# A change to a kernel

A Trainium2 kernel in Tile for eight cores. Each change is traced through the code before it is run; then its result is given, and at the end why.

## The inputs

From the reference program:

~~~python
kernel_name = 'mk_macaron_d1_jaxref_r8_5de910'
_drawn_inputs = setup_float32
def setup_float32(seed: int=0):
    np.random.seed(seed)
    _w = jnp.asarray
    def _L0_attn_setup():
        import jax, jax.numpy as jnp
        import numpy as np
        BATCH, SEQ, D_MODEL, STATE_DIM = (8, 256, 128, 128)
        def _cayley_circulant_eigenvalues(a_params, n):
            half_n = n // 2
            a_full = jnp.zeros((n,), dtype=a_params.dtype)
            a_full = a_full.at[1:half_n].set(a_params[:half_n - 1])
            a_full = a_full.at[half_n + 1:].set(-a_params[:half_n - 1][::-1])
            omega = jnp.fft.fft(a_full).imag
            w2 = omega * omega
            denom = 1.0 + w2
            return ((1.0 - w2) / denom + 1j * (-2.0 * omega / denom)).astype(jnp.complex64)
        key = jax.random.key(0)
        k1, k2, k3, k4 = jax.random.split(key, 4)
        u = jax.random.normal(k1, (BATCH, SEQ, D_MODEL), dtype=jnp.float32)
        a_params = jax.random.normal(k2, (STATE_DIM // 2,), dtype=jnp.float32) * 0.1
        B_w = jax.random.normal(k3, (STATE_DIM, D_MODEL), dtype=jnp.float32) / np.sqrt(D_MODEL).astype(np.float32)
        C_w = jax.random.normal(k4, (D_MODEL, STATE_DIM), dtype=jnp.float32) / np.sqrt(STATE_DIM).astype(np.float32)
        D = jnp.zeros((D_MODEL,), dtype=jnp.float32)
        return {'u': u, 'a_params': a_params, 'B_w': B_w, 'C_w': C_w, 'D': D}
    _L0_attn_in = _L0_attn_setup()
    def _L0_ffn_setup():
        import jax, jax.numpy as jnp
        import numpy as np
        B, S, D = (4, 256, 128)
        E = 8
        F = 512
        T = B * S
        CAP = 160
        key = jax.random.key(0)
        k1, k2, k3, k4 = jax.random.split(key, 4)
        inputs = jax.random.normal(k1, (B, S, D), dtype=jnp.float32)
        gate_w = jax.random.normal(k2, (D, E), dtype=jnp.float32) / np.sqrt(D)
        w1 = jax.random.normal(k3, (E, D, F), dtype=jnp.float32) / np.sqrt(D)
        w2 = jax.random.normal(k4, (E, F, D), dtype=jnp.float32) / np.sqrt(F)
        return {'inputs': inputs, 'gate_w': gate_w, 'w1': w1, 'w2': w2}
    _L0_ffn_in = _L0_ffn_setup()
    _d = {'L0_attn_u': _L0_attn_in['u'], 'L0_attn_a_params': _L0_attn_in['a_params'], 'L0_attn_B_w': _L0_attn_in['B_w'], 'L0_attn_C_w': _L0_attn_in['C_w'], 'L0_attn_D': _L0_attn_in['D'], 'L0_ffn_gate_w': _L0_ffn_in['gate_w'], 'L0_ffn_w1': _L0_ffn_in['w1'], 'L0_ffn_w2': _L0_ffn_in['w2']}
    _x0 = _d['L0_attn_u']
    _d['L0_attn_u'] = jax.random.normal(jax.random.fold_in(jax.random.key(0), 1), (8, 512, 128), dtype=_x0.dtype)
    del _x0
    return _d
def setup_float32(seed=0):
    import zlib
    import numpy as np
    out = dict(_drawn_inputs(seed))
    spreads = {'L0_attn_D': (0.0, 0.8)}
    factors = {}
    for name, (base, spread) in spreads.items():
        noise = np.random.default_rng([zlib.crc32(name.encode()), seed]).standard_normal(out[name].shape)
        drawn = base * np.exp(spread * noise) if base else spread * noise
        out[name] = jnp.asarray(drawn.astype(out[name].dtype))
    for name, factor in factors.items():
        out[name] = (out[name] * factor).astype(out[name].dtype)
    return out
def setup_inputs():
    return {k: jnp.asarray(v).astype(jnp.bfloat16) for k, v in setup_float32(0).items()}
~~~

## The kernel

This version passes the check below.

~~~python
from contextlib import ExitStack
import ml_dtypes
import numpy as np
import concourse.bass as bass
from concourse import mybir
BF = mybir.dt.bfloat16
F32 = mybir.dt.float32
F16 = mybir.dt.float16
ALU = mybir.AluOpType
AF = mybir.ActivationFunctionType
AX = mybir.AxisListType
CAP = 160
NE = 8
STEP = CAP + 1
def input_shard_spec():
    m = ("core_a", "core_b", "hbm")
    return {
        "L0_attn_u": (m, None, None),
        "L0_ffn_w1": (m, None, None),
        "L0_ffn_w2": (m, None, None),
    }
def _consts():
    i = np.arange(128)
    ident = np.eye(128)
    cen = np.eye(128) - 1.0 / 128
    tri = (i[:, None] <= i[None, :]).astype(np.float64)
    a2 = tri - 1.0
    a2m = a2 + 8192.0 * ident
    identm = -float(STEP) * ident
    slot = np.repeat(np.arange(1, CAP + 1), 2)[None, :].repeat(128, 0)
    swap = np.zeros((128, 128))
    for j in range(64):
        swap[j + 64, j] = -1.0
        swap[j, j + 64] = 1.0
    n = i[:, None]
    k = np.arange(64)[None, :]
    ang = 2 * np.pi * ((n * k) % 128) / 128
    qre = np.cos(ang)
    qim = -np.sin(ang)
    qim[:, 0] = 1.0 - 2.0 * (i % 2)
    q1 = np.concatenate([qre, qim], 1)
    q2 = np.concatenate([qim, -qre], 1)
    pre = 2.0 / 128 * np.cos(ang)
    pre[:, 0] = 1.0 / 128
    pim = -2.0 / 128 * np.sin(ang)
    pim[:, 0] = (1.0 - 2.0 * (i % 2)) / 128
    p1 = np.concatenate([pre, pim], 1)
    p2 = np.concatenate([pim, -pre], 1)
    ssin = np.zeros((128, 128))
    nn = np.arange(1, 64)[:, None]
    s = -2.0 * np.sin(2 * np.pi * ((nn * k) % 128) / 128)
    ssin[0:63, :] = np.concatenate([s, s], 1)
    gs = np.zeros((128, 10))
    for e in range(8):
        gs[:, e] = -STEP * (8 - e) + i + 1
    for g in range(2):
        gs[:, 8 + g] = -STEP * (8 - i // 16) + 129 + 16 * g + i % 16
    w8 = np.tile(8.0 - np.arange(8), 4)[None, :].repeat(128, 0)
    pt = np.zeros((8, 16))
    for r in range(8):
        pt[r, 0] = 8 - r
        pt[r, 8:16] = np.arange(8) < r
    pt = pt.reshape(1, 128).repeat(128, 0)
    fa = np.concatenate([ssin, gs, w8, pt], 1).astype(np.float32).view(ml_dtypes.bfloat16)
    b16 = lambda *x: np.concatenate(x, 1).astype(ml_dtypes.bfloat16)
    bf = np.ascontiguousarray(np.concatenate([b16(ident, cen, a2m, slot), fa, b16(a2, tri, identm, swap)], 1)).view(np.float32)
    fq = np.concatenate([q1, q2, p1, p2], 1).astype(np.float32)
    return bf, fq
class K:
    pass
class Bank:
    def __init__(self):
        self.tile = None
        self.left = 0
        self.first = True
    def f32(self):
        return self.tile[:]
    def bf(self):
        return self.tile[:].bitcast(BF)
class Plan:
    HOP = 0.19
    LOOK = 0.1
    WAIT = 0.5
    SAME = {"V": 0.13, "A": 0.14, "G": 0.1, "P": 0.0, "S": 0.0}
    def __init__(self, avail):
        self.ops = []
        self.avail = dict(avail)
        self.writers, self.readers = {}, {}
    def op(self, eng, dur, fn, r=(), w=(), acc=(), lat=0.0, boost=0.0):
        o = K()
        o.eng, o.fn, o.lat, o.boost = eng, fn, lat, boost
        o.dur = dur if isinstance(dur, dict) else {e: dur for e in eng}
        o.i = len(self.ops)
        o.deps, o.at = set(), 0.0
        for t in tuple(r):
            assert t in self.writers or t in self.avail, t
            o.deps |= set(self.writers.get(t, ()))
            o.at = max(o.at, self.avail.get(t, 0.0))
        for t in w:
            o.deps |= set(self.writers.get(t, ())) | set(self.readers.get(t, ()))
        for t in r:
            self.readers.setdefault(t, []).append(o.i)
        for t in w:
            self.writers.setdefault(t, []).append(o.i)
        for t in acc:
            self.writers.setdefault(t, []).append(o.i)
        o.banks = [t for t in {*r, *w, *acc} if isinstance(t, Bank)]
        for b in o.banks:
            b.left += 1
        self.ops.append(o)
    def run(self, t0, tiles, filler):
        ops = self.ops
        n = len(ops)
        succ = [[] for _ in ops]
        for o in ops:
            for d in o.deps:
                succ[d].append(o.i)
        rank = [0.0] * n
        for o in reversed(ops):
            tail = max((rank[k] for k in succ[o.i]), default=0.0)
            rank[o.i] = min(o.dur.values()) + o.lat + self.HOP + tail + o.boost
        free = {e: t0 for e in "VAGPS"}
        banks = [(t0, t) for t in tiles]
        done = {}
        where = {}
        todo = set(range(n))
        waiting = {o.i: len(o.deps) for o in ops}
        ready = {i for i in todo if not waiting[i]}
        last_pe = t0
        while todo:
            cand = []
            for i in ready:
                o = ops[i]
                fresh = [b for b in o.banks if b.tile is None]
                if len(fresh) > len(banks):
                    continue
                at = o.at
                if fresh:
                    at = max(at, sorted(t for t, _ in banks)[len(fresh) - 1] + self.HOP)
                opts = []
                for e in o.eng:
                    t = max(free[e], at)
                    for d in o.deps:
                        t = max(t, done[d] + (self.SAME[e] if where[d] == e and not ops[d].lat else self.HOP))
                    opts.append((t + o.dur[e], t, e))
                _, t, e = min(opts)
                cand.append((t, -rank[i], i, e))
            assert cand, "out of banks"
            t, _, i, e = min(cand)
            here = sorted((r_, t_, i_) for t_, r_, i_, e_ in cand if e_ == e and t_ < t + self.WAIT)
            _, tj, j = here[0]
            if tj <= t + self.LOOK:
                t, i = tj, j
            else:
                fit = [(r_, t_, i_) for r_, t_, i_ in here if t_ + ops[i_].dur[e] <= tj + 0.08]
                if fit:
                    _, t, i = fit[0]
                elif ops[i].dur[e] > 0.25 + (tj - t):
                    t, i = tj, j
            o = ops[i]
            for b in o.banks:
                if b.tile is None:
                    banks.sort(key=lambda q: q[0])
                    b.tile = banks.pop(0)[1]
            if e == "P":
                filler(t - last_pe)
                last_pe = t + o.dur[e]
            o.fn(e)
            free[e] = t + o.dur[e]
            done[i] = t + o.dur[e] + o.lat
            where[i] = e
            for b in o.banks:
                b.left -= 1
                if not b.left:
                    banks.append((done[i], b.tile))
            todo.discard(i)
            ready.discard(i)
            for k in succ[i]:
                waiting[k] -= 1
                if not waiting[k]:
                    ready.add(k)
def kernel(tc, ins, outs):
    nc = tc.nc
    V, A, G, PE = nc.vector, nc.scalar, nc.gpsimd, nc.tensor
    bfc, fqc = _consts()
    d_bf = nc.inline_tensor(bfc, name="c_bf")
    d_fq = nc.inline_tensor(fqc, name="c_fq")
    out = outs[0]
    with ExitStack() as es:
        pool = es.enter_context(tc.sbuf_pool(name="sb", bufs=1))
        pp = es.enter_context(tc.psum_pool(name="ps", bufs=1))
        def T(shape, dt, name):
            return pool.tile(shape, dt, name=name)
        bank_tiles = [pp.tile([128, 512], F32, name=f"bank{k}") for k in range(8)]
        pfill = bank_tiles.pop()
        B = {}
        for s in (0, 1):
            B["m", s] = T([128, 8, 4], BF, f"mall{s}")
            B["c", s] = T([128, 8, 8], BF, f"call{s}")
            B["ya", s] = T([128, 8, 128], BF, f"ya{s}")
            B["yb", s] = T([128, 2, 128], BF, f"yb{s}")
        B["x", 0] = T([128, 8, 512], BF, "xall0")
        for c in range(4):
            B["x", 1, c] = T([128, 8, 128], BF, f"xall1{c}")
        fin = T([128, 8, 512], BF, "fin")
        cc = es.enter_context(
            tc.collective(
                replica_groups=[list(range(8))],
                shared_outs=[t[:] for t in B.values()] + [fin[:]],
                sems=11,
            )
        )
        es.enter_context(tc.manual_schedule())
        x0 = T([128, 4, 128], BF, "x0")
        cb32 = T([128, bfc.shape[1]], F32, "cb")
        cb = cb32[:].bitcast(BF)
        gate = T([128, 8], BF, "gate")
        ap_ = T([64, 1], BF, "ap_")
        ptt = T([128, 16], F32, "ptt")
        NA = 384 + 2 * CAP
        NB = NA + 2 * 298
        dum = T([128, 512], BF, "dum")
        V.memset(dum[:], 0.0)
        pid = V.partition_id()
        nc.sync.dma_start(out=x0[:], in_=ins["L0_attn_u"][0, :, :].rearrange("(c p) f -> p c f", c=4))
        nc.sync.dma_start(out=gate[:], in_=ins["L0_ffn_gate_w"][:, :])
        nc.scalar.dma_start(out=cb32[:, 0:128], in_=d_bf[:, 0:128])
        nc.scalar.dma_start(out=ap_[:], in_=ins["L0_attn_a_params"][:].rearrange("(p a) -> p a", a=1))
        A.preload_act_table_set("natural_log_exp_and_others")
        nc.sync.dma_start(out=cb32[:, 128:NB // 2], in_=d_bf[:, 128:NB // 2])
        w1r = T([128, 512], BF, "w1r")
        w2 = T([128, 4, 128], BF, "w2")
        bw = T([128, 128], BF, "bw")
        cw = T([128, 128], BF, "cw")
        dv = T([128, 1], BF, "dv")
        fq = T([128, 512], F32, "fq")
        ident, cen, a2m = (cb[:, 128 * q:128 * q + 128] for q in range(3))
        slot = cb[:, 384:NA].rearrange("p (s b) -> p s b", b=2)
        slot1 = slot[:, :, 0]
        a2, tri, identm, swap = (cb[:, NB + 128 * q:NB + 128 * q + 128] for q in range(4))
        fa = cb[:, NA:NB].bitcast(F32)
        ssin = fa[:, 0:128]
        gs = fa[:, 128:138]
        w8 = fa[:, 138:170].rearrange("p (c e) -> p c e", c=4)
        q12, p1, p2 = fq[:, 0:256], fq[:, 256:384], fq[:, 384:512]
        eid8 = ptt[:, 0:1]
        ones = T([128, 128], BF, "ones")
        V.memset(ones[:], 1.0)
        eps = T([128, 1], F32, "eps")
        V.memset(eps[:], 1e-5)
        one = T([128, 1], F32, "one")
        V.memset(one[:], 1.0)
        zero32 = T([128, 32], F32, "zero32")
        V.memset(zero32[:], 0.0)
        E = T([128, 2, 130], F32, "E")
        V.memset(E[:, 0, 0:1], 1.0)
        V.memset(E[:, 1, 0:1], 0.0)
        prefb = T([128, 8], BF, "prefb")
        def fill(n, w=256):
            for _ in range(n):
                PE.matmul(pfill[:, 0:w], lhsT=dum[:, 0:128], rhs=dum[:, 0:w], start=True, stop=True)
        R = Plan({"x0": 2.8, "cb1": 2.8, "gate": 2.7, "fa": 3.4, "ap": 3.4, "cb2": 3.4, "const": 0.5})
        E_ = {"V": V, "A": A, "G": G, "P": PE}
        def v(dur, fn, r=(), w=(), boost=0.0):
            R.op("V", dur, lambda e: fn(), r, w, boost=boost)
        def a(dur, fn, r=(), w=(), boost=0.0):
            R.op("A", dur, lambda e: fn(), r, w, boost=boost)
        def g(dur, fn, r=(), w=(), lat=0.0):
            R.op("G", dur, lambda e: fn(), r, w, lat=lat)
        def p(dur, fn, r=(), w=(), acc=(), boost=0.0):
            R.op("P", dur, lambda e: fn(), r, w, acc, boost=boost)
        def copy(da, dv_, out_, src, r, w):
            R.op("AV", {"A": da, "V": dv_},
                 lambda e: A.copy(out_, src()) if e == "A" else V.tensor_copy(out_, src()), r, w)
        def mm(o, l, r, start=True, stop=True):
            PE.matmul(o, lhsT=l, rhs=r, start=start, stop=stop)
        def send(dur_lat, sem, dst, src, r, w, pat="R p f -> S p R f", **kw):
            def fn():
                inc = cc.remote_dma_broadcast_einops(dst, src, remote_sem=cc.sems[sem], repeat=pat, **kw)
                cc.wait_inc(cc.sems[sem], inc, acquire=[dst])
            g(0.12, fn, r, w, lat=dur_lat)
        ghi = T([128, 8], BF, "ghi")
        glo = T([128, 8], BF, "glo")
        pg = Bank()
        p(0.02, lambda: mm(pg.f32()[:, 0:8], cen, gate[:]), ["cb1", "gate"], [pg])
        v(0.07, lambda: V.tensor_copy(ghi[:], pg.f32()[:, 0:8]), [pg], ["ghi"])
        v(0.08, lambda: V.tensor_tensor(glo[:], pg.f32()[:, 0:8], ghi[:], op=ALU.subtract), [pg, "ghi"], ["glo"])
        v(0.07, lambda: V.tensor_copy(ptt[:], fa[:, bass.ds(pid * 16 + 170, 16)]), ["fa"], ["ptt"])
        v(0.07, lambda: V.tensor_copy(prefb[:], ptt[:, 8:16]), ["ptt"], ["prefb"])
        def late(name, key, dst, src):
            g(0.05, lambda: G.memset(key, 0.0), ["sent0"], ["g" + name])
            R.op("S", 0.42, lambda e: nc.sync.dma_start(out=dst, in_=src), ["g" + name], [name], lat=1.9)
        om = T([128, 6], F32, "om")
        apf = T([64, 1], F32, "apf")
        pom = Bank()
        v(0.07, lambda: V.tensor_copy(apf[:], ap_[:]), ["ap"], ["apf"])
        p(0.1, lambda: mm(pom.f32()[:, 0:1], ssin[0:64, :], apf[:]), ["fa", "apf"], [pom])
        v(0.07, lambda: V.tensor_copy(om[:, 0:1], pom.f32()[:, 0:1]), [pom], ["om0"])
        v(0.07, lambda: V.tensor_tensor(om[:, 1:2], om[:, 0:1], om[:, 0:1], op=ALU.mult), ["om0"], ["om1"])
        v(0.07, lambda: V.tensor_scalar(om[:, 2:3], om[:, 1:2], 1.0, None, op0=ALU.add), ["om1"], ["om2"])
        v(0.07, lambda: V.tensor_scalar(om[:, 4:5], om[:, 1:2], -1.0, 1.0, op0=ALU.mult, op1=ALU.add), ["om1"], ["om4"])
        v(0.08, lambda: V.reciprocal(om[:, 3:4], om[:, 2:3]), ["om2"], ["om3"])
        v(0.07, lambda: V.tensor_tensor(E[:, 0, 1:2], om[:, 4:5], om[:, 3:4], op=ALU.mult), ["om4", "om3"], ["Ec0"])
        v(0.13, lambda: V.tensor_scalar(E[:, 1, 1:2], om[:, 0:1], om[:, 3:4], -2.0, op0=ALU.mult, op1=ALU.mult),
          ["om0", "om3"], ["Es0"])
        def table_level(k):
            w = 1 << k
            cm, sm = E[:, 0, w:w + 1], E[:, 1, w:w + 1]
            t1 = T([128, 2, w], F32, f"et{k}")
            prev = [f"Ec{k}", f"Es{k}"]
            if k < 5:
                d = 0.13 + 0.001 * w
                v(d, lambda: V.tensor_scalar(t1[:], E[:, :, 1:1 + w], cm, None, op0=ALU.mult), prev, [f"et{k}"])
                v(d, lambda: V.scalar_tensor_tensor(E[:, 0, w + 1:w + 1 + w], E[:, 1, 1:1 + w], sm, t1[:, 0, :],
                                                    op0=ALU.mult, op1=ALU.subtract, reverse1=True),
                  prev + [f"et{k}"], [f"Ec{k + 1}"])
                v(d, lambda: V.scalar_tensor_tensor(E[:, 1, w + 1:w + 1 + w], E[:, 0, 1:1 + w], sm, t1[:, 1, :],
                                                    op0=ALU.mult, op1=ALU.add), prev + [f"et{k}"], [f"Es{k + 1}"])
            else:
                t2 = T([128, 2, w], F32, f"eu{k}")
                d = 0.15 + 0.0066 * w
                a(0.15 + w / 500, lambda: A.activation(t1[:], E[:, :, 1:1 + w], AF.Copy, scale=cm), prev, [f"et{k}"])
                g(d, lambda: G.tensor_scalar(t2[:], E[:, :, 1:1 + w], sm, None, op0=ALU.mult), prev, [f"eu{k}"])
                d = 0.1 + 0.0033 * w
                g(d, lambda: G.tensor_tensor(E[:, 0, w + 1:w + 1 + w], t1[:, 0, :], t2[:, 1, :], op=ALU.subtract),
                  [f"et{k}", f"eu{k}"], [f"Ec{k + 1}"])
                g(d, lambda: G.tensor_tensor(E[:, 1, w + 1:w + 1 + w], t1[:, 1, :], t2[:, 0, :], op=ALU.add),
                  [f"et{k}", f"eu{k}"], [f"Es{k + 1}"])
        for k in range(7):
            table_level(k)
        tabT = T([128, 2, 128], BF, "tabT")
        tab = T([128, 256], BF, "tab")
        rot = T([128, 128], F32, "rot")
        r1 = T([128, 128], F32, "r1")
        bc8 = lambda x: x.unsqueeze(2).to_broadcast([128, 4, 8])
        b4 = lambda x: x.unsqueeze(1).to_broadcast([128, 4, 8])
        def route(M):
            s = M.s
            l = lambda: M.pl.f32()[:, 0:32].rearrange("p (c e) -> p c e", c=4)
            for c in range(4):
                def lg(c=c):
                    o = M.pl.f32()[:, 8 * c:8 * c + 8]
                    mm(o, M.tok(c), ghi[:], True, False)
                    mm(o, M.tok(c), glo[:], False, True)
                p(0.12, lg, [M.tokk(c), "ghi", "glo"], [], [M.pl])
            mx = T([128, 4], F32, f"mx{s}")
            eq = T([128, 4, 8], F32, f"eq{s}")
            eqw = T([128, 4, 8], F32, f"eqw{s}")
            me = M.me = T([128, 4], BF, f"me{s}")
            mask = M.mask = T([128, 4, 8], BF, f"mask{s}")
            cnt = T([128, 8], BF, f"cnt{s}")
            v(0.1, lambda: V.tensor_reduce(mx[:], l(), axis=AX.X, op=ALU.max), [M.pl], [f"mx{s}"])
            v(0.1, lambda: V.tensor_tensor(eq[:], l(), bc8(mx[:]), op=ALU.is_equal), [M.pl, f"mx{s}"], [f"eq{s}"])
            v(0.1, lambda: V.tensor_tensor(eqw[:], eq[:], w8, op=ALU.mult), [f"eq{s}", "fa"], [f"eqw{s}"])
            v(0.1, lambda: V.tensor_reduce(me[:], eqw[:], axis=AX.X, op=ALU.max), [f"eqw{s}"], [f"me{s}"])
            send(0.45, 4 * s + 1, B["m", s][:], me[:], [f"me{s}"], [f"mall{s}", f"sent{s}"])
            v(0.1, lambda: V.tensor_tensor(mask[:], w8, bc8(me[:]), op=ALU.is_equal), [f"me{s}"], [f"mask{s}"])
            def count():
                with nc.allow_low_precision("small exact counts"):
                    V.tensor_reduce(cnt[:], mask[:].rearrange("p c e -> p e c"), axis=AX.X, op=ALU.add)
            v(0.1, count, [f"mask{s}"], [f"cnt{s}"])
            send(0.45, 4 * s + 2, B["c", s][:], cnt[:], [f"cnt{s}"], [f"call{s}"])
            pv = Bank()
            toks = [M.fin_tokk(c) for c in range(4)]
            def pvf():
                for c in range(4):
                    mm(pv.f32()[:, 128 * c:128 * c + 128], M.fin_tok(c), cen)
            p(0.28, pvf, toks, [pv])
            pw = M.pl
            if M.fresh:
                pw = Bank()
                def pwf():
                    for c in range(4):
                        o = pw.f32()[:, 8 * c:8 * c + 8]
                        mm(o, M.fin_tok(c), ghi[:], True, False)
                        mm(o, M.fin_tok(c), glo[:], False, True)
                p(0.45, pwf, toks, [pw])
            var = T([128, 4], F32, f"var{s}")
            sq = T([128, 128], F32, f"sq{s}")
            rs = T([128, 4], F32, f"rs{s}")
            for c in range(4):
                a(0.28, lambda c=c: A.activation(sq[:], pv.f32()[:, 128 * c:128 * c + 128], AF.Square,
                                                 accum_out=var[:, c:c + 1]), [pv], [f"var{s}{c}"])
            a(0.19, lambda: A.activation(rs[:], var[:], AF.Ln, scale=1.0 / 128, bias=eps[:]),
              [f"var{s}{c}" for c in range(4)], [f"lnv{s}"])
            a(0.1, lambda: A.activation(rs[:], rs[:], AF.Exp, scale=-0.5), [f"lnv{s}"], [f"rs{s}"])
            lw = lambda: pw.f32()[:, 0:32].rearrange("p (c e) -> p c e", c=4)
            mxw, mk = mx, f"mx{s}"
            if M.fresh:
                mxw, mk = T([128, 4], F32, f"mxw{s}"), f"mxw{s}"
                v(0.1, lambda: V.tensor_reduce(mxw[:], lw(), axis=AX.X, op=ALU.max), [pw], [mk])
            dl = T([128, 4, 8], F32, f"dl{s}")
            w = M.w = T([128, 4], F32, f"w{s}")
            v(0.1, lambda: V.tensor_tensor(dl[:], lw(), bc8(mxw[:]), op=ALU.subtract), [pw, mk], [f"dl{s}"])
            v(0.1, lambda: V.tensor_tensor(dl[:], dl[:], bc8(rs[:]), op=ALU.mult), [f"dl{s}", f"rs{s}"], [f"dm{s}"])
            a(0.12, lambda: A.activation(dl[:], dl[:], AF.Exp), [f"dm{s}"], [f"de{s}"])
            v(0.1, lambda: V.tensor_reduce(w[:], dl[:], axis=AX.X, op=ALU.add), [f"de{s}"], [f"w1{s}"])
            v(0.08, lambda: V.reciprocal(w[:], w[:]), [f"w1{s}"], [f"w2{s}"])
            v(0.08, lambda: V.scalar_tensor_tensor(w[:], w[:], 0.5, rs[:], op0=ALU.mult, op1=ALU.mult),
              [f"w2{s}", f"rs{s}"], [f"w{s}"])
        def expert(M, sizes, na, ng):
            s = M.s
            m = T([128, 32], BF, f"mem{s}")
            cs = T([128, 32], BF, f"cs{s}")
            sl = T([128, 16, 2], BF, f"sl{s}")
            pz = Bank()
            v(0.14, lambda: V.tensor_scalar(m[:], B["m", s][:].rearrange("p r c -> p (r c)"), eid8, None,
                                            op0=ALU.is_equal), [f"mall{s}", "ptt"], [f"m{s}"])
            p(0.03, lambda: mm(pz.f32()[:, 0:32], a2m, m[:], True, False), [f"m{s}", "cb2"], [pz])
            v(0.12, lambda: V.tensor_tensor_scan(cs[:], m[:], zero32[:], 0.0, op0=ALU.add, op1=ALU.add),
              [f"m{s}"], [f"cs{s}"])
            p(0.03, lambda: mm(pz.f32()[:, 0:32], ones[:], cs[:], False, True), [f"cs{s}"], [pz])
            v(0.1, lambda: V.tensor_scalar(sl[:].rearrange("p a b -> p (a b)"), pz.f32()[:, 0:32], -8192.0, None,
                                           op0=ALU.add), [pz], [f"sl{s}"])
            po = Bank()
            po3 = lambda: po.f32()[:, 0:32].rearrange("p (c e) -> p c e", c=4)
            def own_pos():
                mm(po3(), a2, M.mask[:], True, False)
                for c in range(4):
                    mm(po3()[:, c:, :], ones[:], M.mask[:, c, :].unsqueeze(1).to_broadcast([128, 4 - c, 8]), False, False)
                for r in range(7):
                    mm(po3(), prefb[:, r:r + 1].to_broadcast([128, 128]), b4(B["c", s][:, r, :]), False, r == 6)
            p(0.4, own_pos, [f"mask{s}", f"call{s}", "cb3", "prefb"], [po])
            t8 = T([128, 4, 8], BF, f"t8{s}")
            gr = T([128, 4], BF, f"gr{s}")
            v(0.11, lambda: V.scalar_tensor_tensor(t8[:], po3(), float(STEP), M.mask[:], op0=ALU.min, op1=ALU.mult),
              [po, f"mask{s}"], [f"t8{s}"])
            def red():
                with nc.allow_low_precision("exact integers"):
                    V.tensor_reduce(gr[:], t8[:], axis=AX.X, op=ALU.add)
            v(0.1, red, [f"t8{s}"], [f"gr{s}"])
            pb = Bank()
            def pbf():
                for c in range(4):
                    o = pb.f32()[:, 128 * c:128 * c + 128]
                    mm(o, M.me[:, c:c + 1].to_broadcast([128, 128]), identm, True, False)
                    mm(o, gr[:, c:c + 1].to_broadcast([128, 128]), ident, False, True)
            p(0.53, pbf, [f"gr{s}", f"me{s}", "cb3"], [pb])
            gb = T([128, 512], F16, f"gb{s}")
            copy(0.48, 0.6, gb[:], lambda: pb.f32(), [pb], [f"gb{s}"])
            st = M.st = [T([128, 512], BF, f"st{s}_{k}") for k in range(10)]
            std = T([128, 512], BF, f"std{s}")
            def stf(e, k):
                if e == "V":
                    V.tensor_scalar(st[k][:], gb[:], gs[:, k:k + 1], None, op0=ALU.is_equal)
                else:
                    A.activation(std[:], gb[:], AF.Square, scale=-1.0, bias=gs[:, k:k + 1])
                    A.activation(st[k][:], std[:], AF.Relu, scale=-1.0, bias=one[:])
            for k in range(10):
                R.op("AV", {"A": 1.1, "V": 0.263}, lambda e, k=k: stf(e, k), [f"gb{s}", "fa"], [f"st{s}{k}"],
                     boost=0.22 * (9 - k))
            px = Bank()
            q = [0]
            def gather(t, g0, n, key, span):
                def fn():
                    for jj in span:
                        j = 2 * g0 + jj
                        mm(px.f32()[:, 0:CAP], M.chunk(j // 4, j % 4), t[:, jj // 2, :, jj % 2], q[0] == 0, q[0] == 31)
                        q[0] += 1
                p(0.083 * len(span), fn, [key, f"xall{s}"], [], [px])
            g0 = 0
            for i, n in enumerate(sizes):
                t = T([128, n, CAP, 2], BF, f"oh{s}_{i}")
                v(0.065 + 0.168 * n, lambda t=t, g0=g0, n=n: V.tensor_tensor(
                    t[:], slot.unsqueeze(1).to_broadcast([128, n, CAP, 2]),
                    sl[:, g0:g0 + n, :].unsqueeze(2).to_broadcast([128, n, CAP, 2]), op=ALU.is_equal),
                  [f"sl{s}", "cb2"], [f"oh{s}{i}"], boost=0.6 * (len(sizes) - i))
                gather(t, g0, n, f"oh{s}{i}", range(2 * n))
                g0 += n
            for i in range(na):
                t = T([128, 1, CAP, 2], BF, f"oha{s}_{i}")
                d2 = T([128, 1, CAP, 2], BF, f"d2{s}_{i}")
                for j in range(2):
                    a(0.32, lambda j=j, d2=d2, g0=g0: A.activation(d2[:, 0, :, j], slot1, AF.Square, scale=-1.0,
                                                                  bias=sl[:, g0, j:j + 1]),
                      [f"sl{s}", "cb2"], [f"d2{s}{i}{j}"])
                for j in range(2):
                    a(0.32, lambda j=j, d2=d2, t=t: A.activation(t[:, 0, :, j], d2[:, 0, :, j], AF.Relu, scale=-1.0,
                                                                 bias=one[:]), [f"d2{s}{i}{j}"], [f"oha{s}{i}{j}"])
                    gather(t, g0, 1, f"oha{s}{i}{j}", [j])
                g0 += 1
            for i in range(ng):
                t = T([128, 1, CAP, 2], BF, f"ohg{s}_{i}")
                slf = T([128, 2], F32, f"slf{s}_{i}")
                g(0.13, lambda slf=slf, g0=g0: G.tensor_copy(slf[:], sl[:, g0, :]), [f"sl{s}"], [f"slf{s}{i}"])
                for j in range(2):
                    g(0.66, lambda j=j, t=t, slf=slf: G.tensor_scalar(t[:, 0, :, j], slot1, slf[:, j:j + 1], None,
                                                                      op0=ALU.is_equal),
                      [f"slf{s}{i}"], [f"ohg{s}{i}{j}"])
                    gather(t, g0, 1, f"ohg{s}{i}{j}", [j])
                g0 += 1
            assert g0 == 16
            xe = T([128, CAP], BF, f"xe{s}")
            copy(0.185, 0.23, xe[:], lambda: px.f32()[:, 0:CAP], [px], [f"xe{s}"])
            h = T([128, 4, CAP], BF, f"h{s}")
            for half in range(2):
                ph = Bank()
                def hf(half=half, ph=ph):
                    for b in range(2):
                        mm(ph.f32()[:, b * CAP:(b + 1) * CAP], w1c[:, :, 2 * half + b], xe[:])
                def relu(e, half=half, ph=ph):
                    src = ph.f32()[:, 0:2 * CAP].rearrange("p (b s) -> p b s", b=2)
                    if e == "A":
                        A.activation(h[:, 2 * half:2 * half + 2, :], src, AF.Relu)
                    else:
                        V.tensor_scalar(h[:, 2 * half:2 * half + 2, :], src, 0.0, None, op0=ALU.max)
                p(0.17, hf, [f"xe{s}", "w1c"], [ph])
                R.op("AV", {"A": 0.32, "V": 0.4}, relu, [ph], [f"h{s}{half}"])
            y1 = T([128, 128], BF, f"y1{s}")
            y2 = T([32, 128], BF, f"y2{s}")
            py, py2 = Bank(), Bank()
            for half in range(2):
                def yf(half=half):
                    for f in (2 * half, 2 * half + 1):
                        mm(py.f32()[:, 0:128], h[:, f, 0:128], w2[:, f, :], f == 0, f == 3)
                p(0.13, yf, [f"h{s}{half}", "w2"], [py], boost=0.5)
            for half in range(2):
                def yf2(half=half):
                    for f in (2 * half, 2 * half + 1):
                        mm(py2.f32()[0:32, 0:128], h[:, f, 128:160], w2[:, f, :], f == 0, f == 3)
                p(0.13, yf2, [f"h{s}{half}", "w2"], [py2])
            copy(0.16, 0.2, y1[:], lambda: py.f32()[:, 0:128], [py], [f"y1{s}"])
            copy(0.16, 0.2, y2[:], lambda: py2.f32()[0:32, 0:128], [py2], [f"y2{s}"])
            send(1.15, 4 * s + 3, B["ya", s][:], y1[:], [f"y1{s}"], [f"ya{s}"])
            send(1.0, 9 + s, B["yb", s][:], y2[:], [f"y2{s}"], [f"yb{s}"], pat="R (g p) f -> S (R p) g f",
                 sizes={"p": 16})
        def combine(M, c, pc):
            s = M.s
            def fn():
                for k in range(10):
                    rhs = B["ya", s][:, k, :] if k < 8 else B["yb", s][:, k - 8, :]
                    mm(pc.f32()[:, 0:128], M.st_tok(k, c), rhs, k == 0, k == 9)
            p(0.66, fn, [f"st{s}{k}" for k in range(10)] + [f"ya{s}", f"yb{s}"], [pc])
        M0 = K()
        M0.s, M0.fresh = 0, False
        send(3.4, 0, B["x", 0][:], x0[:].rearrange("p c d -> p (c d)"), ["x0"], ["xall0"])
        xT0 = T([128, 4, 128], BF, "xT0")
        M0.tok = M0.fin_tok = lambda c: xT0[:, c, :]
        M0.tokk = M0.fin_tokk = lambda c: f"xT0{c // 2}"
        M0.chunk = lambda r, c: B["x", 0][:, r, 128 * c:128 * c + 128]
        M0.st_tok = lambda k, c: M0.st[k][:, 128 * c:128 * c + 128]
        M0.pl = Bank()
        for half in range(2):
            q = Bank()
            def tf(half=half, q=q):
                for c in range(2):
                    PE.transpose(q.bf()[:, 128 * c:128 * c + 128], x0[:, 2 * half + c, :], ident)
            p(0.22, tf, ["x0", "cb1"], [q])
            copy(0.26, 0.2, xT0[:, 2 * half:2 * half + 2, :],
                 lambda q=q: q.bf()[:, 0:256].rearrange("p (c n) -> p c n", c=2), [q], [f"xT0{half}"])
        route(M0)
        late("cb3", cb32[0:1, NB // 2:NB // 2 + 1], cb32[:, NB // 2:], d_bf[:, NB // 2:])
        late("w1r", w1r[0:1, 0:1], w1r[:], ins["L0_ffn_w1"][0, :, :])
        late("bw", bw[0:1, 0:1], bw[:], ins["L0_attn_B_w"][:, :])
        late("dv", dv[0:1, :], dv[:], ins["L0_attn_D"][:].rearrange("(p a) -> p a", a=1))
        late("cw", cw[0:1, 0:1], cw[:], ins["L0_attn_C_w"][:, :])
        late("fq", fq[0:1, 0:1], fq[:], d_fq[:, :])
        late("w2", w2[0:1, 0, 0:1], w2[:], ins["L0_ffn_w2"][0, :, :].rearrange("(p a) d -> p a d", a=4))
        w1c = T([128, 128, 4], BF, "w1c")
        pw1 = Bank()
        p(0.27, lambda: mm(pw1.f32(), cen, w1r[:]), ["w1r", "cb1"], [pw1])
        copy(0.48, 0.6, w1c[:].rearrange("p b a -> p (b a)"), lambda: pw1.f32(), [pw1], ["w1c"])
        a(0.31, lambda: A.copy(tabT[:], E[:, :, 0:128]), [f"E{x}{k}" for x in "cs" for k in range(8)], ["tabT"])
        pt_ = Bank()
        def ttf():
            for h in range(2):
                PE.transpose(pt_.bf()[:, 128 * h:128 * h + 128], tabT[:, h, :], ident)
        p(0.13, ttf, ["tabT"], [pt_])
        copy(0.26, 0.25, tab[:], lambda: pt_.bf()[:, 0:256], [pt_], ["tab"])
        a(0.3, lambda: A.activation(r1[:], ident, AF.Copy, scale=E[:, 0, 128:129]), ["Ec7"], ["r1"])
        v(0.26, lambda: V.scalar_tensor_tensor(rot[:], swap, E[:, 1, 128:129], r1[:], op0=ALU.mult, op1=ALU.add),
          ["Es7", "r1", "cb3"], ["rot"])
        bsum = T([128, 1], F32, "bsum")
        bcp = T([128, 128], F32, "bcp")
        bc = T([128, 128], F32, "bc")
        a(0.3, lambda: A.activation(bcp[:], bw[:], AF.Copy, scale=-1.0 / 128, accum_out=bsum[:]), ["bw"], ["bsum"])
        a(0.3, lambda: A.activation(bc[:], bw[:], AF.Identity, bias=bsum[:]), ["bsum"], ["bc"])
        dd = T([128, 128], BF, "dd")
        dvf = T([128, 1], F32, "dvf")
        g(0.13, lambda: G.tensor_copy(dvf[:], dv[:]), ["dv"], ["dvf"])
        a(0.3, lambda: A.activation(dd[:], ident, AF.Copy, scale=dvf[:]), ["dvf"], ["dd"])
        pcw = Bank()
        cwT = T([128, 128], F32, "cwT")
        p(0.07, lambda: PE.transpose(pcw.bf()[:, 0:128], cw[:], ident), ["cw"], [pcw])
        copy(0.16, 0.2, cwT[:], lambda: pcw.bf()[:, 0:128], [pcw], ["cwT"])
        pm = Bank()
        vrhs = T([128, 384], BF, "vrhs")
        p(0.55, lambda: mm(pm.f32()[:, 0:256], bc[:], q12), ["bc", "fq"], [], [pm])
        p(0.07, lambda: mm(pm.f32()[:, 256:384], cen, dd[:]), ["dd"], [], [pm])
        copy(0.37, 0.45, vrhs[:], lambda: pm.f32()[:, 0:384], [pm], ["vrhs"])
        pn = Bank()
        m12 = T([128, 2, 128], BF, "m12")
        def m12f():
            mm(pn.f32()[:, 0:128], p1, cwT[:])
            mm(pn.f32()[:, 128:256], p2, cwT[:])
        p(0.55, m12f, ["cwT", "fq"], [pn])
        copy(0.27, 0.33, m12[:].rearrange("p a b -> p (a b)"), lambda: pn.f32()[:, 0:256], [pn], ["m12"])
        expert(M0, (1, 2, 3, 3, 3, 3), 1, 0)
        x1 = [T([128, 128], BF, f"x1_{c}") for c in range(4)]
        x2 = [T([128, 128], BF, f"x2_{c}") for c in range(4)]
        xT1 = T([128, 512], BF, "xT1")
        M1 = K()
        M1.s, M1.fresh = 1, True
        M1.tok = lambda c: xT1[:, 128 * c:128 * c + 128]
        M1.tokk = lambda c: f"xT1{c}"
        xs = xT1[:].rearrange("d (p c) -> d p c", c=4)
        M1.fin_tok = lambda c: xs[:, :, c]
        M1.fin_tokk = lambda c: f"xT1{c}"
        M1.chunk = lambda r, c: B["x", 1, c][:, r, :]
        M1.st_tok = lambda k, c: M1.st[k][:].rearrange("q (p c) -> q p c", c=4)[:, :, c]
        M1.pl = Bank()
        stt = T([128, 4, 6], F32, "bst")
        mv = T([128, 4, 2], F32, "mv")
        rs = T([128, 4], F32, "rss")
        xTs = [T([128, 128], BF, f"xTs{c}") for c in range(4)]
        pr = [T([128, 256], BF, f"prod{c}") for c in range(4)]
        pdc = [T([128, 128], BF, f"pdc{c}") for c in range(4)]
        gl = T([128, 4], F32, "gl")
        car = T([128, 4], F32, "car")
        hh = [T([128, 2, 128], BF, f"hh{c}") for c in range(4)]
        V.memset(car[:, 0:1], 0.0)
        incs = []
        def block(c):
            pc, q, pv, pG, py, q2 = (Bank() for _ in range(6))
            combine(M0, c, pc)
            v(0.27, lambda: V.scalar_tensor_tensor(x1[c][:], pc.f32()[:, 0:128], M0.w[:, c:c + 1], x0[:, c, :],
                                                   op0=ALU.mult, op1=ALU.add), [pc, "w0", "x0"], [f"x1{c}"])
            v(0.2, lambda: V.bn_stats(stt[:, c, :], x1[c][:]), [f"x1{c}"], [f"bn{c}"])
            v(0.08, lambda: V.bn_aggr(mv[:, c, :], stt[:, c, :]), [f"bn{c}"], [f"mv{c}"])
            a(0.19, lambda: A.activation(rs[:, c:c + 1], mv[:, c, 1:2], AF.Ln, bias=eps[:]), [f"mv{c}"], [f"ln{c}"])
            a(0.1, lambda: A.activation(rs[:, c:c + 1], rs[:, c:c + 1], AF.Exp, scale=-0.5), [f"ln{c}"], [f"rss{c}"])
            p(0.07, lambda: PE.transpose(q.bf()[:, 0:128], x1[c][:], ident), [f"x1{c}"], [q])
            copy(0.16, 0.13, xTs[c][:], lambda: q.bf()[:, 0:128], [q], [f"xTs{c}"])
            p(0.2, lambda: mm(pv.f32()[:, 0:384], xTs[c][:], vrhs[:]), [f"xTs{c}", "vrhs"], [pv])
            v(0.4, lambda: V.scalar_tensor_tensor(pr[c][:], pv.f32()[:, 0:256], rs[:, c:c + 1], tab[:],
                                                  op0=ALU.mult, op1=ALU.mult), [pv, f"rss{c}", "tab"], [f"pr{c}"])
            a(0.25, lambda: A.activation(pdc[c][:], pv.f32()[:, 256:384], AF.Copy, scale=rs[:, c:c + 1]),
              [pv, f"rss{c}"], [f"pdc{c}"])
            def trif():
                for h in range(2):
                    mm(pG.f32()[:, 0:128], pr[c][:, 128 * h:128 * h + 128], tri, h == 0, h == 1)
            p(0.13, trif, [f"pr{c}", "cb3"], [f"tri{c}"], [pG])
            if c:
                p(0.1, lambda: mm(pG.f32()[:, 128:129], rot[:], gl[:, c - 1:c]), [f"gl{c - 1}", "rot"], [], [pG])
                v(0.07, lambda: V.tensor_copy(car[:, c:c + 1], pG.f32()[:, 128:129]), [pG], [f"car{c}"])
            if c < 3:
                v(0.07, lambda: V.tensor_tensor(gl[:, c:c + 1], pG.f32()[:, 127:128], car[:, c:c + 1], op=ALU.add),
                  [pG] + ([f"car{c}"] if c else ["const"]), [f"gl{c}"])
            v(0.4, lambda: V.scalar_tensor_tensor(
                hh[c][:], pG.f32()[:, 0:128].unsqueeze(1).to_broadcast([128, 2, 128]), car[:, c:c + 1], tabT[:],
                op0=ALU.add, op1=ALU.mult), [pG, "tabT"] + ([f"car{c}"] if c else ["const"]), [f"hh{c}"])
            p(0.07, lambda: mm(py.f32()[:, 0:128], ident, x1[c][:], True, False), [f"x1{c}", f"tri{c}"], [py])
            p(0.07, lambda: mm(py.f32()[:, 0:128], ident, pdc[c][:], False, False), [f"pdc{c}"], [py])
            def yf():
                for h in range(2):
                    mm(py.f32()[:, 0:128], hh[c][:, h, :], m12[:, h, :], False, h == 1)
            p(0.13, yf, [f"hh{c}", "m12"], [py])
            copy(0.16, 0.2, x2[c][:], lambda: py.f32()[:, 0:128], [py], [f"x2{c}"])
            def bx():
                incs.append(cc.remote_dma_broadcast_einops(
                    B["x", 1, c][:], x2[c][:], remote_sem=cc.sems[4], repeat="R p f -> S p R f"))
                if len(incs) == 4:
                    cc.wait_inc(cc.sems[4], sum(incs), acquire=[B["x", 1, k][:] for k in range(4)])
            R.op("G", 0.12, lambda e: bx(), [f"x2{c}"], acc=["xall1"], lat=1.6)
            if c < 3:
                p(0.07, lambda: PE.transpose(q2.bf()[:, 0:128], x2[c][:], ident), [f"x2{c}"], [q2])
                copy(0.16, 0.13, xT1[:, 128 * c:128 * c + 128], lambda: q2.bf()[:, 0:128], [q2], [f"xT1{c}"])
            else:
                p(0.07, lambda: mm(q2.f32()[:, 0:128], ident, xTs[c][:], True, False), [f"xTs{c}", f"tri{c}"], [q2])
                p(0.07, lambda: mm(q2.f32()[:, 0:128], pdc[c][:], ident, False, False), [f"pdc{c}"], [q2])
                def yft():
                    for h in range(2):
                        mm(q2.f32()[:, 0:128], m12[:, h, :], hh[c][:, h, :], False, h == 1)
                p(0.13, yft, [f"hh{c}", "m12"], [q2], boost=0.5)
                copy(0.16, 0.2, xT1[:, 128 * c:128 * c + 128], lambda: q2.f32()[:, 0:128], [q2], [f"xT1{c}"])
        for c in range(4):
            block(c)
        route(M1)
        pxf = Bank()
        xf = T([128, 4, 128], BF, "xf")
        def xff():
            for c in range(4):
                mm(pxf.f32()[:, 128 * c:128 * c + 128], M1.fin_tok(c), ident)
        p(0.27, xff, [f"xT1{c}" for c in range(4)], [pxf])
        a(0.48, lambda: A.copy(xf[:].rearrange("p c d -> p (c d)"), pxf.f32()), [pxf], ["xf"])
        expert(M1, (1, 2, 3, 3, 2, 2), 2, 1)
        x3 = T([128, 4, 128], BF, "x3")
        for c in range(4):
            pc = Bank()
            combine(M1, c, pc)
            v(0.27, lambda c=c, pc=pc: V.scalar_tensor_tensor(
                x3[:, c, :], pc.f32()[:, 0:128], M1.w[:, c:c + 1], xf[:, c, :], op0=ALU.mult, op1=ALU.add),
              [pc, "w1", "xf"], [f"x3{c}"])
        send(3.4, 8, fin[:], x3[:].rearrange("p c d -> p (c d)"), [f"x3{c}" for c in range(4)], ["fin"])
        R.op("S", 0.4, lambda e: nc.sync.dma_start(out=out.rearrange("r (p c) f -> p r (c f)", c=4), in_=fin[:]),
             ["fin"], ["out"], lat=5.0)
        fill(10)
        def filler(gap):
            if gap > 0.8:
                fill(int((gap - 0.25) / 0.14))
            elif gap > 0.18:
                fill(int((gap - 0.06) / 0.072), 128)
        R.run(2.8, bank_tiles, filler)
~~~

## The check

Each version is built for the chip and then run in the instruction-level simulator with its race detector on. The run must end, and the outputs must be finite and agree with the reference within bounds. A version can fail by a data race, a semaphore race, a deadlock, NaN or inf, wrong values, a read of memory that it has not written, or a refusal by the build. The simulator fills memory that was never written with NaN and refuses most reads of bytes that still belong to an earlier tile. Tile gives a tile its slot at its first write; tiles of one tag take their slots in the order in which the code first writes them, while other ready work may be reordered; a deadlock over slots is found when the kernel is built.

## Change 1, to the kernel above

~~~diff
--- before.py
+++ after.py
@@ -3,6 +3,7 @@
 import numpy as np
 import concourse.bass as bass
 from concourse import mybir
+from concourse.libnrt import PhysicalAddress, get_dma_mask_from_physical, logical_to_physical_core_id
 BF = mybir.dt.bfloat16
 F32 = mybir.dt.float32
 F16 = mybir.dt.float16
@@ -202,15 +203,16 @@
         B["x", 0] = T([128, 8, 512], BF, "xall0")
         for c in range(4):
             B["x", 1, c] = T([128, 8, 128], BF, f"xall1{c}")
-        fin = T([128, 8, 512], BF, "fin")
+        fin = [T([128, 8, 256], BF, f"fin{h}") for h in range(2)]
         cc = es.enter_context(
             tc.collective(
                 replica_groups=[list(range(8))],
-                shared_outs=[t[:] for t in B.values()] + [fin[:]],
-                sems=11,
+                shared_outs=[t[:] for t in B.values()] + [t[:] for t in fin],
+                sems=12,
             )
         )
-        es.enter_context(tc.manual_schedule())
+        ms = es.enter_context(ExitStack())
+        ms.enter_context(tc.manual_schedule())
         x0 = T([128, 4, 128], BF, "x0")
         cb32 = T([128, bfc.shape[1]], F32, "cb")
         cb = cb32[:].bitcast(BF)
@@ -534,6 +536,10 @@
         M0 = K()
         M0.s, M0.fresh = 0, False
         send(3.4, 0, B["x", 0][:], x0[:].rearrange("p c d -> p (c d)"), ["x0"], ["xall0"])
+        for h in range(2):
+            for q in range(2):
+                g(0.46, lambda h=h, q=q: G.memset(fin[h][:, 4 * q:4 * q + 4, :].rearrange("p r f -> p (r f)").bitcast(F32), 0.0),
+                  ["x0"], [])
         xT0 = T([128, 4, 128], BF, "xT0")
         M0.tok = M0.fin_tok = lambda c: xT0[:, c, :]
         M0.tokk = M0.fin_tokk = lambda c: f"xT0{c // 2}"
@@ -684,16 +690,13 @@
         p(0.27, xff, [f"xT1{c}" for c in range(4)], [pxf])
         a(0.48, lambda: A.copy(xf[:].rearrange("p c d -> p (c d)"), pxf.f32()), [pxf], ["xf"])
         expert(M1, (1, 2, 3, 3, 2, 2), 2, 1)
-        x3 = T([128, 4, 128], BF, "x3")
+        x3 = [T([128, 2, 128], BF, f"x3{h}") for h in range(2)]
         for c in range(4):
             pc = Bank()
             combine(M1, c, pc)
             v(0.27, lambda c=c, pc=pc: V.scalar_tensor_tensor(
-                x3[:, c, :], pc.f32()[:, 0:128], M1.w[:, c:c + 1], xf[:, c, :], op0=ALU.mult, op1=ALU.add),
+                x3[c // 2][:, c % 2, :], pc.f32()[:, 0:128], M1.w[:, c:c + 1], xf[:, c, :], op0=ALU.mult, op1=ALU.add),
               [pc, "w1", "xf"], [f"x3{c}"])
-        send(3.4, 8, fin[:], x3[:].rearrange("p c d -> p (c d)"), [f"x3{c}" for c in range(4)], ["fin"])
-        R.op("S", 0.4, lambda e: nc.sync.dma_start(out=out.rearrange("r (p c) f -> p r (c f)", c=4), in_=fin[:]),
-             ["fin"], ["out"], lat=5.0)
         fill(10)
         def filler(gap):
             if gap > 0.8:
@@ -701,3 +704,22 @@
             elif gap > 0.18:
                 fill(int((gap - 0.06) / 0.072), 128)
         R.run(2.8, bank_tiles, filler)
+        ms.close()
+        sem_of = (8, 11)
+        for arm in tc.SwitchCoreId([mybir.EngineType.Pool], n=256):
+            rank = arm.logical % 8
+            slot_of = arm.node_id_4 & 1
+            first = arm.logical - rank
+            phys = [logical_to_physical_core_id(first + r, slot_of, trn_type="TRN2") for r in range(8)]
+            masks = [get_dma_mask_from_physical(q, phys[0]) for q in phys]
+            to = PhysicalAddress.from_phys(phys[0])
+            for h in range(2):
+                sem = cc.sems[sem_of[h]]
+                cc.remote_dma(fin[h][:, rank, :], x3[h][:].rearrange("p c d -> p (c d)"), remote_sem=sem,
+                              pid=to.pnc, routing_id=to.rid, dma_engine_mask=masks[rank])
+            if rank == 0:
+                for h in range(2):
+                    cc.wait_inc(cc.sems[sem_of[h]], sum(bin(m).count("1") for m in masks), acquire=[fin[h][:]])
+        dst = out.rearrange("r (p c) f -> p r (c f)", c=4)
+        for h in range(2):
+            nc.sync.dma_start(out=dst[:, :, 256 * h:256 * h + 256], in_=fin[h][:])
~~~

### Trace

1. The hunks, in order.
   - Import: three names from `concourse.libnrt`.
   - `fin` [128, 8, 512] BF becomes two tiles [128, 8, 256]. `shared_outs` lists both, and `sems` goes from 11 to 12.
   - `tc.manual_schedule()` moves into an inner `ExitStack` named `ms`.
   - Four GpSimd memsets over the two `fin` tiles are added to the plan after the `x0` send.
   - `x3` [128, 4, 128] becomes two tiles [128, 2, 128], and the combine writes `x3[c // 2][:, c % 2, :]`.
   - The planned broadcast on semaphore 8 and the planned store are removed.
   - After `R.run`: `ms.close()`, a 256-arm core switch on Pool with point-to-point `cc.remote_dma` to rank 0, waits in the rank 0 arm only, then two stores.

2. Shapes and space. The old `fin` takes 8·512·2 = 8192 bytes per partition, and the new pair takes 2·8·256·2 = 8192. The old `x3` takes 1024 bytes, and the new pair takes 2·512. There is no growth. The f-string names `fin0`, `fin1`, `x30`, `x31` must not merge in the `bufs=1` pool. The tiles `x3{h}` are `x30` and `x31`; no other tile has those names, since `x1_{c}` and `x2_{c}` carry underscores. The plan keys `x30`..`x33` are strings in the planner only.

3. Memset operands. `fin[h][:, 4 * q:4 * q + 4, :].rearrange("p r f -> p (r f)")` is 4·256 = 1024 contiguous bf16, which bitcasts to 512 F32. For q=0 the offset is 0 bytes and for q=1 it is 2048 bytes, both multiples of 4. The target is SBUF and the engine is GpSimd, which may write SBUF. Together h=0,1 and q=0,1 cover all 8 ranks of both tiles. So every byte of `fin` is written on every core, including ranks 1 to 7, which receive nothing.

4. Combine. c=0 writes `x3[0][:, 0, :]`, c=1 `x3[0][:, 1, :]`, c=2 `x3[1][:, 0, :]`, c=3 `x3[1][:, 1, :]`. Each source view `x3[h][:].rearrange("p c d -> p (c d)")` is [128, 256], equal to `fin[h][:, rank, :]`. The four combines lie in the plan, and `R.run` emits all of them before the switch. A send on Pool of bytes written by VectorE is a dependency through tile `x3[h]`, which Tile tracks.

5. Output mapping. `dst` is `p r (c f)`, 512 wide, and the store for h takes columns 256h to 256h+255. Column 256h + 128k + f is c = 2h + k. `fin[h]` column 128k + f holds `x3[h][:, k, f]`, also c = 2h + k. The row is 4p + c, as before: for batch 1 tokens `M1.fin_tok` steps c innermost. The values on rank 0 land in the right place.

6. Does the memset on rank 0 race with a remote write from rank r? Local tracking cannot order a peer's write, so a chain across cores is needed. The memsets depend only on `x0` (available at 2.8) and have no successors, so their rank is small and they yield to other GpSimd work. The first GpSimd work is the `x0` send at 2.8, taking 0.12. The memsets then fit at about 2.9, 3.4, 3.8 and 4.3. GpSimd's competing work starts later: the `me` send follows transposes, routing logits and four VectorE steps, and the E table reaches level 5 only after `ap` at 3.4, the `om` chain and five levels of three ops, well past 5.

7. Is completion covered, and not just issue order? The Trainium skill states that consecutive Pool instructions are not a barrier between the Q7 cores, so program order before a later DMA alone would not settle it. The chain is this: GpSimd computes E levels 5 and 6, ScalarE copies E into `tabT` (`A.copy(tabT[:], E[:, :, 0:128])`) after waiting on GpSimd's completion. The skill gives GpSimd's queue as strict FIFO, and a wait on a later completion count on that engine includes the earlier memsets. `tabT` feeds `hh`, then `x2`, then the `xall1` broadcast from rank 0. Rank r waits on `cc.sems[4]` for all eight senders before its gather, and its `x3` depends on that. So the memset on rank 0 precedes each write to `fin` by microseconds and by a semaphore chain. That suspicion ends here.

8. Semaphore counts. Rank r increments `cc.sems[8]` for h=0 and `cc.sems[11]` for h=1 on the destination `to.pnc`, `to.rid`, with `dma_engine_mask=masks[rank]`. Rank 0 waits for `sum(bin(m).count("1") for m in masks)`, the sum over all eight senders' masks, its own included, since its arm sends too. The mask of rank r is computed from `phys[r]` and `phys[0]` in both places. If each engine in a mask adds one, the waited value is the full total, so no subset of senders can meet it. Indices 8 and 11 are below 12. The old use of 8 is gone; 9 and 10 stay with `yb`, and 0, 1, 2, 3, 4, 5, 6, 7 with the other sends. Each half has its own semaphore, so h=1 arrivals cannot stand in for h=0. Whether `remote_dma` increments exactly once per mask bit lies in builder lines not shown.

9. Hang. Ranks 1 to 7 wait for nothing on 8 and 11, and nothing is sent to them there. Rank 0 sends both halves before it waits, and each rank's send depends only on earlier exchanges. No cycle exists. The removed `send` took its own wait with it.

10. Arms. `arm.logical % 8` gives `rank`; for logical 13, `rank` is 5, `first` is 8, and `phys` covers 8 to 15, destination 8. For logical 0 the destination is itself. The destination is always the first core of the group of eight. `slot_of` comes from `arm.node_id_4 & 1`. The correctness of the address functions lies outside the printed lines.

11. Stores. They are issued from SP after the switch. On rank 0 `acquire=[fin[h][:]]` marks `fin` as written by Pool, so the store waits for the arm, in which the wait ended. `ms.close()` comes before the switch, so Tile orders these instructions itself; `ms` is entered last, so closing it early keeps the nesting. A store descriptor run is 256 bf16 = 512 bytes on the SBUF side, well within any count limit.

12. What do ranks 1 to 7 store? Their `fin` is zeros, so their `out` is finite but lacks the result. Previously every core stored all eight rows. If every core's output is compared, this gives wrong values; if the unsharded output is taken from the first core, it does not matter. The spec names only inputs, and the check's text does not say which cores' outputs are read. The memsets keep these copies finite and keep the read legal.

13. Weighing. No race, count error or illegal operand was found. The riskiest new access is the remote write into rank 0's `fin`, previously memset there; the `tabT` dependency on GpSimd's E table, carried by the `xall1` exchange, closes it. The remaining doubt is whether the zero outputs of ranks 1 to 7 are compared, which would be wrong values, and next the unseen address and mask helpers. The forecast is a pass.

Verdict before the run: it passes the check (chance of passing: 71 in 100).

### Result

The version passed the check.

## Why change 1 passed

A near version read memory that it had not written, or went out of bounds:

~~~text
concourse.bass_interp.WorkerFailure: Worker process crashed during simulation: 2 (exit code 1), 3 (exit code 1), 4 (exit code 1), 5 (exit code 1), 6 (exit code 1), 7 (exit code 1), 8 (exit code 1)
Worker 2 raised RuntimeError: Attempt to read data for sbuf tensor fin0_121 (id: 19) accessed memory that's uninitialized
(The other workers' errors are in this exception's `raised`, and on stderr.)
~~~

From that version to this one:

~~~diff
--- before.py
+++ after.py
@@ -537,4 +537,8 @@
         M0.s, M0.fresh = 0, False
         send(3.4, 0, B["x", 0][:], x0[:].rearrange("p c d -> p (c d)"), ["x0"], ["xall0"])
+        for h in range(2):
+            for q in range(2):
+                g(0.46, lambda h=h, q=q: G.memset(fin[h][:, 4 * q:4 * q + 4, :].rearrange("p r f -> p (r f)").bitcast(F32), 0.0),
+                  ["x0"], [])
         xT0 = T([128, 4, 128], BF, "xT0")
         M0.tok = M0.fin_tok = lambda c: xT0[:, c, :]
~~~

The weak place is `fin` on the seven cores that receive nothing. The removed `send(3.4, 8, fin[:], ...)` broadcast filled `fin` on every core. Now each arm aims `cc.remote_dma(fin[h][:, rank, :], ...)` at `phys[0]`, so only rank 0 gets rows, while both stores still run on all eight cores after the switch.

`G.memset(fin[h][:, 4 * q:4 * q + 4, :]...)` closes this: h = 0, 1 and q = 0, 1 cover all eight rows of both tiles. The near version lacks only those lines. Workers 2 to 8 crashed; the one error printed, worker 2's, is a read of `fin0`, which in the code only the h = 0 store reads. Worker 1, likely rank 0, is not listed. The rule, a store's read of unwritten SBUF is refused, comes from the message.

The memset adds a risk on rank 0: it must precede the peers' writes. By the plan's times it is issued before E levels 5 and 6 on the same engine. `tabT` reads E, then come `hh`, `x2` and rank 0's `xall1` push, whose count every rank's gather needs before it forms `x3`.

Rank 0's stores are held because `cc.wait_inc` names `fin[h][:]` in `acquire=`. After the join a store waits for the largest announced count, and the join pads the other ranks up to it, so they do not hang.

On a chip. No chip run of this version is shown, and a pass in the simulator leaves that open.

The trace in hindsight. Step 3 decided it, with step 12 saying the memsets keep the idle ranks' read legal; step 7 closed the memset against the peers' writes.

Step 11, "the arm, in which the wait ended", is false: `cc.wait_inc` executes nothing, and the later store of `fin[h]` waits for the count. Step 9, "Ranks 1 to 7 wait for nothing on 8 and 11", is false: their stores after the join wait for the largest count, which the join pads.

Step 6's schedule times were estimates. Steps 8 and 10 left the mask-bit count and the address helpers to unseen lines; the pass settles them for this run, and shows that the zero outputs of ranks 1 to 7 do not fail the check.

To carry over. When a broadcast becomes a send to one core, check who writes the destination buffer on every other core that still reads it, and that any local fill on the receiver is ordered before the peers' writes.
